# A change to a kernel

A Trainium2 kernel in raw Bass. Each change is traced through the code before it is run; then its result is given, and at the end why.

## The inputs

From the reference program:

~~~python
kernel_name = 'mk_macaron_d1_jaxref_r4_1d248c'
_drawn_inputs = setup_inputs
def setup_inputs(seed: int=0):
    np.random.seed(seed)
    _w = jnp.asarray
    def _L0_attn_setup():
        import jax, jax.numpy as jnp
        import numpy as np
        import math
        B, S, D = (4, 512, 256)
        H = 16
        HD = D // H
        DL = 64
        LAMBDA_DECAY = 0.01
        key = jax.random.key(seed)
        ks = jax.random.split(key, 8)
        sc = lambda fan_in: 1.0 / math.sqrt(fan_in)
        return {'x': jax.random.normal(ks[0], (B, S, D), dtype=jnp.float32), 'W_q': jax.random.normal(ks[1], (D, D), dtype=jnp.float32) * sc(D), 'W_k': jax.random.normal(ks[2], (D, D), dtype=jnp.float32) * sc(D), 'W_v': jax.random.normal(ks[3], (D, D), dtype=jnp.float32) * sc(D), 'W_o': jax.random.normal(ks[4], (D, D), dtype=jnp.float32) * sc(D), 'W_down_kv': jax.random.normal(ks[5], (D, DL), dtype=jnp.float32) * sc(D), 'W_up_k': jax.random.normal(ks[6], (DL, D), dtype=jnp.float32) * sc(DL), 'W_up_v': jax.random.normal(ks[7], (DL, D), dtype=jnp.float32) * sc(DL)}
    _L0_attn_in = _L0_attn_setup()
    def _L0_ffn_setup():
        import jax, jax.numpy as jnp
        import numpy as np
        EMBED = 256
        NUM_EXPERTS = 8
        TOP_K = 2
        key = jax.random.key(seed)
        ks = jax.random.split(key, 6)
        scale = EMBED ** (-0.5)
        return {'x': jax.random.normal(ks[0], (4, 1024, EMBED), jnp.float32), 'router_w': jax.random.normal(ks[1], (EMBED, NUM_EXPERTS), jnp.float32) * scale, 'router_b': jnp.zeros((NUM_EXPERTS,), jnp.float32), 'we_gate': jax.random.normal(ks[2], (NUM_EXPERTS, EMBED, EMBED), jnp.float32) * scale, 'we_up': jax.random.normal(ks[3], (NUM_EXPERTS, EMBED, EMBED), jnp.float32) * scale, 'we_down': jax.random.normal(ks[4], (NUM_EXPERTS, EMBED, EMBED), jnp.float32) * scale}
    _L0_ffn_in = _L0_ffn_setup()
    _d = {'L0_attn_x': _L0_attn_in['x'], 'L0_attn_W_q': _L0_attn_in['W_q'], 'L0_attn_W_k': _L0_attn_in['W_k'], 'L0_attn_W_v': _L0_attn_in['W_v'], 'L0_attn_W_o': _L0_attn_in['W_o'], 'L0_attn_W_down_kv': _L0_attn_in['W_down_kv'], 'L0_attn_W_up_k': _L0_attn_in['W_up_k'], 'L0_attn_W_up_v': _L0_attn_in['W_up_v'], 'L0_ffn_router_w': _L0_ffn_in['router_w'], 'L0_ffn_router_b': _L0_ffn_in['router_b'], 'L0_ffn_we_gate': _L0_ffn_in['we_gate'], 'L0_ffn_we_up': _L0_ffn_in['we_up'], 'L0_ffn_we_down': _L0_ffn_in['we_down']}
    _x0 = _d['L0_attn_x']
    _d['L0_attn_x'] = jax.random.normal(jax.random.fold_in(jax.random.key(seed), 1), (16, 1024, 256), dtype=_x0.dtype)
    del _x0
    return _d
def setup_inputs(seed=0):
    import zlib
    import numpy as np
    out = dict(_drawn_inputs(seed))
    spreads = {'L0_ffn_router_b': (0.0, 0.1)}
    factors = {}
    for name, (base, spread) in spreads.items():
        noise = np.random.default_rng([zlib.crc32(name.encode()), seed]).standard_normal(out[name].shape)
        drawn = base * np.exp(spread * noise) if base else spread * noise
        out[name] = jnp.asarray(drawn.astype(out[name].dtype))
    for name, factor in factors.items():
        out[name] = (out[name] * factor).astype(out[name].dtype)
    return out
~~~

## The kernel

This version passes the check below. Parts that the changes do not touch are left out, as marked.

~~~python
import concourse.bass as bass
from concourse import mybir
from contextlib import ExitStack
import numpy as np
F32 = mybir.dt.float32
BF16 = mybir.dt.bfloat16
F32R = mybir.dt.float32r
I32 = mybir.dt.int32
U32 = mybir.dt.uint32
ACT = mybir.ActivationFunctionType
ALU = mybir.AluOpType
AX = mybir.AxisListType
D = 256
# ... lines 14 to 17 left out
E = 8
B = 16
# ... lines 20 to 22 left out
NBLK = 272
# ... lines 24 to 27 left out
        self.engine, self.met = engine, {}
    def wait_ge(self, sem, n):
        if n > self.met.get(id(sem), 0):
            self.met[id(sem)] = n
            self.engine.wait_ge(sem, n)
class Signal:
    def __init__(self, sem, base):
        self.sem, self.base = sem, base
    def at(self, n):
        return self.sem, (self.base + n if n > 0 else 0)
class Signals:
    def __init__(self, nc, ctx):
        self.nc, self.ctx, self.sems, self.value = nc, ctx, {}, {}
    def new(self, name, total):
        if name not in self.sems:
            self.sems[name] = self.ctx.enter_context(self.nc.semaphore(name))
            self.value[name] = 0
        s = Signal(self.sems[name], self.value[name])
        self.value[name] += total
        return s
# ... lines 48 to 53 left out
        self.sem, self.n = sem, 0
    def end(self, instruction):
        instruction.then_inc(self.sem, 1)
        self.n += 1
        return self.sem, self.n
def fence(w, ends):
    for sem, n in ends:
# ... lines 61 to 73 left out
            self.P, self.EX, self.M = sb("P", [128, NT, 2]), sb("EX", [128, NT, 2]), sb("M", [128, NT, 2])
            self.first, self.fin = sb("first", [128, self.NR]), sb("fin", [128, self.NR])
class Moe:
    XB, Z, NX, NYB, CBF = 8, 4, 8, 6, 3
    def __init__(self, nc, sig, NT, xin, out, xs, ys, cst, w, begin, tag, tables=None, routes=None):
        self.nc, self.NT, self.NG, self.begin, self.xs, self.ys = nc, NT, NT // 4, begin, xs, ys
        self.cst, self.wt, self.tables, self.routed = cst, w, tables, routes is not None
# ... lines 81 to 105 left out
            self.P, self.EX, self.M = sb("P", [128, NT, 2]), sb("EX", [128, NT, 2]), sb("M", [128, NT, 2])
# ... lines 107 to 124 left out
        self.loaded = sig.new("m_loaded", 16 * (3 if self.routed else 8))
# ... lines 126 to 139 left out
        self.rows, self.gate_diff, self.gate_exp, self.gates = (
            sig.new("m_" + n, 1) for n in ("rows", "gate_diff", "gate_exp", "gates"))
# ... lines 142 to 156 left out
    def route_memory(self, sb):
        NT, Z, XB = self.NT, self.Z, self.XB
        self.xT = sb("xT", [128, Z, 2, 512])
        self.st, self.mv = sb("st", [128, Z, 4, 6]), sb("mv", [128, Z, 4, 2])
        self.ve, self.sq, self.rs = sb("ve", [128, Z, 4]), sb("sq", [128, Z, 4]), sb("rs", [128, Z, 4])
# ... lines 162 to 182 left out
    def sync(self, e, w):
        XB, NG, NX, NYB, NB = self.XB, self.NG, self.NX, self.NYB, self.NB
        fence(w, self.begin)
        for dst, src in ((self.ident[:], self.cst["ident"]), (self.misc[:], self.cst["misc"]), (self.jf[:], self.cst["jf"])):
            e.dma_start(dst, src).then_inc(self.loaded.sem, 16)
        def load(g):
            w.wait_ge(*self.scattered[g % XB].at(128 * (g // XB)))
            e.dma_start(self.X[:, g % XB], self.xv[g]).then_inc(self.x_in[g % XB].sem, 16)
# ... lines 191 to 196 left out
        else:
            for dst, src in ((self.trif[:], self.cst["tri"]), (self.rw[:], self.wt["rw"].rearrange("(k p) n -> p k n", p=128)),
                             (self.rb[:], self.wt["rb"].rearrange("(o n) -> o n", o=1).to_broadcast([128, E]))):
                e.dma_start(dst, src).then_inc(self.loaded.sem, 16)
# ... lines 201 to 211 left out
        for x in range(self.NR):
            r = e.value_load(self.padi[0:1, x:x + 1], min_val=0, max_val=self.NR * self.CAP - 128)
            e.dma_start(self.xs[bass.ds(r, 128), :], self.zero[:]).then_inc(self.padded.sem, 16)
# ... lines 215 to 222 left out
        def xload(j):
            w.wait_ge(*self.xg_turned.at(j - NX + 1))
            r = e.value_load(self.tabR[0:1, j:j + 1], min_val=0, max_val=self.NR * self.CB - 1)
            e.dma_start(self.xg[:, j % NX], self.xs[bass.ds(r * 128, 128), :]).then_inc(self.xg_in[j % NX].sem, 16)
        def combine(groups, q):
            fetch, _add, store = self.stage(groups, q)
            for g in store:
                w.wait_ge(*self.added.at(g + 1))
# ... lines 231 to 236 left out
        for j in range(NB + 2):
            if j >= 2:
                w.wait_ge(*self.y_taken.at(j - 1))
                e.dma_start(self.ys[128 * (j - 2):128 * (j - 1), :], self.yb[:, (j - 2) % NYB]).then_inc(self.y_out[(j - 2) % NYB].sem, 16)
            if j == 4 and self.tables:
                w.wait_ge(*self.rows.at(1))
                e.dma_start(self.tables[0], self.yi[:]).then_inc(self.loaded.sem, 16)
                w.wait_ge(*self.gates.at(1))
                e.dma_start(self.tables[1], self.G[:]).then_inc(self.loaded.sem, 16)
# ... lines 246 to 255 left out
    def tensor(self, e, w, bank):
        NG, NB, Z = self.NG, self.NB, self.Z
        fence(w, self.begin)
        w.wait_ge(*self.loaded.at(48 if self.routed else 96))
        for g in range(0 if self.routed else NG + 4):
            if 0 <= (i := g - 2) < NG:
                z, xb = i % Z, i % self.XB
                w.wait_ge(*self.normed.at(i + 1))
# ... lines 264 to 332 left out
    def scalar(self, e, w, bank):
# ... lines 334 to 360 left out
        for j in range(NB + 2):
# ... lines 362 to 370 left out
            if j >= 2:
# ... lines 372 to 374 left out
                e.activation(self.yb[:, i % self.NYB], bank[6 + i % 2][:, 0:D], ACT.Copy).then_inc(self.y_taken.sem, 1)
    def vector(self, e, w, bank, own):
# ... lines 377 to 381 left out
        w.wait_ge(*self.loaded.at(48 if self.routed else 96))
# ... lines 383 to 389 left out
        for g in range(0 if self.routed else NG + 4):
            if 0 <= (i := g - 4) < NG:
# ... lines 392 to 397 left out
                e.tensor_tensor(base[:, 1 - zb], base[:, zb], rkb[:, 32:40], ALU.add).then_inc(self.rk_taken.sem, 1)
# ... lines 399 to 412 left out
                e.tensor_copy(self.idx[:, xb], self.P[:, 4 * i:4 * i + 4, :]).then_inc(self.placed.sem, 1)
            if 0 <= (i := g - 3) < NG:
                z = i % Z
                w.wait_ge(*self.logits.at(i + 1))
                e.tensor_tensor(self.lg[:, z], bank[4 + i % 2][:, 0:32].rearrange("p (t e) -> p t e", t=4),
                                self.rb[:].rearrange("p (o e) -> p o e", o=1).to_broadcast([128, 4, E]), ALU.add).then_inc(self.lg_taken.sem, 1)
# ... lines 419 to 433 left out
                e.tensor_tensor(self.O[:, z], self.OH[:, z, :, 0, :], self.OH[:, z, :, 1, :], ALU.add).then_inc(self.picked.sem, 1)
            if 0 <= (i := g - 1) < NG:
                z, xb = i % Z, i % self.XB
                sq, rs, ve = self.sq[:, z, :], self.rs[:, z, :], self.ve[:, z, :]
# ... lines 438 to 451 left out
                ins.then_inc(self.normed.sem, 1)
            if g < NG:
                z, xb = g % Z, g % self.XB
                w.wait_ge(*self.x_in[xb].at(16 * (g // self.XB + 1)))
# ... lines 456 to 461 left out
                e.tensor_scalar_add(self.ve[:, z, :], self.mv[:, z, :, 1], EPS).then_inc(self.var.sem, 1)
# ... lines 463 to 509 left out
        def split_x(j):
            w.wait_ge(*self.xg_hi.at(j + 1))
            w.wait_ge(*self.gu_done.at(j - 2))
            e.tensor_tensor(self.xgT[:, j % 3, 1], bank[j % 2][:, 0:256], self.xgT[:, j % 3, 0].bitcast(F32), ALU.subtract).then_inc(self.xg_lo.sem, 1)
        def add(groups, q):
            for g in self.stage(groups, q)[1]:
                z = g % self.CBF
                w.wait_ge(*self.xc_in[z].at(16 * (g // self.CBF + 1)))
                w.wait_ge(*self.y_in[z].at(128 * (g // self.CBF + 1)))
# ... lines 519 to 524 left out
                ins.then_inc(self.added.sem, 1)
        split_x(0)
        split_x(1)
        for j in range(NB + 2):
            if j < NB:
                w.wait_ge(*self.silu.at(j + 1))
                w.wait_ge(*self.h_turned.at(j - 1))
                e.tensor_tensor(self.hb[:, j % 2], self.sg[:, j % 2], bank[2 + j % 2][:, 256:512], ALU.mult).then_inc(self.h_done.sem, 1)
            if j == 4:
                self.results(e, w, own)
            if 1 <= j < NB + 1:
# ... lines 536 to 540 left out
                e.tensor_tensor(self.hT[:, i % 2, 1], bank[4 + i % 2][:, 0:256], self.hT[:, i % 2, 0].bitcast(F32), ALU.subtract).then_inc(self.h_split.sem, 1)
# ... lines 542 to 551 left out
    def split_weight(self, e, w, i):
        dst = self.shares[i][1]
        w.wait_ge(*self.w_hi.at(i + 1))
        e.tensor_tensor(dst[1], self.wst[:, i % 4], dst[0].bitcast(F32), ALU.subtract).then_inc(self.w_lo.sem, 1)
    def results(self, e, w, own):
        P, T1, G = self.P, self.T1, self.G
# ... lines 558 to 565 left out
        e.tensor_copy(self.yi[:], P[:]).then_inc(self.rows.sem, 1)
        e.tensor_tensor(G[:, :, 1], self.M[:, :, 1], self.M[:, :, 0], ALU.subtract).then_inc(self.gate_diff.sem, 1)
# ... lines 568 to 572 left out
        e.tensor_tensor(G[:, :, 1], G[:, :, 1], G[:, :, 0], ALU.mult).then_inc(self.gates.sem, 1)
    def gpsimd(self, e, w):
# ... lines 575 to 583 left out
        def gather(groups, q, blocks):
            for g in self.stage(groups, q)[0]:
# ... lines 586 to 588 left out
                w.wait_ge(*self.rows.at(1))
                w.wait_ge(*self.added.at(g - self.CBF + 1))
                for t in range(4):
                    for k in range(2):
                        e.indirect_dma_start(
                            self.Y[:, z, 2 * t + k, :], None, self.ys[0:128 * blocks, :],
                            bass.IndirectOffsetOnAxis(ap=self.yi[:, 4 * g + t, k:k + 1], axis=0)).then_inc(self.y_in[z].sem, 16)
# ... lines 596 to 604 left out
class Attention:
    NS, NP, LEAD, DIAG = 3, 4, 4, 7
    ORDER = (0, 1, 2, 3, 7, 4, 5, 6)
    def __init__(self, nc, sig, x0, ys, tables, x1, x2, parts, mdram, xs, routes, cst, w, begin):
        self.xs, self.routes = xs, routes
        self.nc, self.x0, self.ys, self.tables, self.x1, self.x2 = nc, x0, ys, tables, x1, x2
# ... lines 611 to 617 left out
        self.P, self.Sd = sb("P", [128, NP, S]), sb("Sd", [128, 4, 8, 128])
        self.V = sb("V", [128, 2, 8, H, 17])
        self.XR, self.xT, self.lat = sb("XR", [128, 8, D]), sb("xT", [128, 2, S]), sb("lat", [DL, S])
        self.qs = sb("qs", [128, 2, 2, 512])
        self.pt = sb("pt", [128, 2, 3, 2, 512], BF16)
# ... lines 623 to 628 left out
        self.wq, self.wk, self.wo = sb("wq", [128, 2, D]), sb("wk", [128, 2, D]), sb("wo", [128, 2, D])
        self.wd, self.wuk, self.wuv = sb("wd", [128, 2, DL]), sb("wuk", [DL, D]), sb("wuv", [DL, D])
# ... lines 631 to 633 left out
        self.st, self.mv = sb("st", [128, 6]), sb("mv", [128, 8, 2])
        self.ve, self.sq, self.rs, self.half = sb("ve", [128, 8]), sb("sq", [128, 8]), sb("rs", [128, 8]), sb("half", [128, 8])
# ... lines 636 to 638 left out
        self.RX, self.rxT = sb("RX", [128, 2, 2, D]), sb("rxT", [128, 2, 256])
# ... lines 640 to 642 left out
        self.rst, self.rmv = sb("rst", [128, 2, 6]), sb("rmv", [128, 2, 2])
        self.rve, self.rsq, self.rrs = sb("rve", [128, 2]), sb("rsq", [128, 2]), sb("rrs", [128, 2])
        self.lg, self.m8, self.i8 = sb("lg", [128, 2, E]), sb("m8", [128, 2, 8]), sb("i8", [128, 2, 8], U32)
        self.OH, self.O = sb("OH", [128, 2, 2, E]), sb("O", [128, 2, E], BF16)
# ... lines 647 to 652 stand in the diff
        self.loaded, self.x_in = sig.new("a_loaded", 16 * 15), sig.new("a_x_in", 48 * B)
        self.y_in, self.x1_out = sig.new("a_y_in", 256 * B), sig.new("a_x1_out", 16 * B)
        self.m_out, self.parts_out = sig.new("a_m_out", 16 * NPAIR), sig.ring("a_parts_out", [96 * 4 * B] * 2)
        self.stacked = sig.ring("a_stacked", [144 * n for n in shares_of(NPAIR, NS)])
        self.m_rows = sig.ring("a_m_rows", [64 * n for n in shares_of(NPAIR, NS)])
        self.res_in, self.res_out = sig.ring("a_res_in", [32 * B] * 2), sig.ring("a_res_out", [32 * B] * 2)
        self.ones_set, self.v_ones, self.v_zero = (sig.new("a_" + n, 1) for n in ("ones_set", "v_ones", "v_zero"))
        self.w_ready = sig.new("a_w_ready", 2)
        self.added, self.var, self.normed = (sig.new("a_" + n, B * k) for n, k in (("added", 2), ("var", 1), ("normed", 1)))
        self.part_hi, self.part_lo = (sig.new("a_" + n, 16 * B) for n in ("part_hi", "part_lo"))
        self.filled, self.taken = sig.new("a_filled", len(self.unit)), sig.new("a_taken", len(self.unit))
        self.s_filled, self.s_read = sig.new("a_s_filled", 34 * NPAIR + 20 * B), sig.new("a_s_read", 34 * NPAIR + 20 * B)
        self.shifted = sig.new("a_shifted", 2 * NPAIR)
        self.m_max = sig.new("a_m_max", NPAIR)
        self.weighed, self.ou_copied = sig.new("a_weighed", 8 * NPAIR), sig.new("a_ou_copied", NPAIR)
        self.spread = sig.new("a_spread", B)
        self.r_consts = sig.new("a_r_consts", 1)
        self.r_var, self.r_normed, self.r_logits, self.r_picked = (sig.new("a_r_" + n, 4 * B) for n in ("var", "normed", "logits", "picked"))
        self.r_scattered = sig.ring("a_r_scattered", [64 * 2 * B] * 2)
    def order(self):
        NPAIR, LEAD = self.NPAIR, self.LEAD
        yield from (("weight", 0), ("weight", 1), ("weight", 2))
        yield from (i for i in self.gather_order(0) if i)
        gather, units = [(b, self.gather_order(b)) for b in range(1, B)], [(b, self.unit_order(b)) for b in range(B)]
        begun, late, outs, route, after, split = set(), [], [], [], [], None
# ... lines 678 to 683 left out
        def routing():
            for unit in list(route):
                for item in unit[1]:
                    if item is None:
                        break
                    yield item
                else:
                    route.remove(unit)
        for item in units[0][1]:
            if item:
# ... lines 694 to 699 stand in the diff
            p, kb = divmod(s, 8)
            if kb == 0 and 2 <= p + 2 < NPAIR:
                while units and units[0][0] <= (p + 2) // 8 and (p + 2 >= 4 or units[0][0]):
                    while gather and gather[0][0] <= units[0][0]:
                        yield from advance(gather)
                    yield from advance(units)
# ... lines 706 to 717 left out
            if after and after[0][0] <= s:
                split = after.pop(0)[1]
                yield from (("mturn", split), ("sub", 2 * split))
# ... lines 721 to 732 left out
            yield from routing()
            for _ in range(2 if s < 48 else 1):
                if gather and gather[0][0] - 1 in begun:
                    yield from advance(gather)
# ... lines 737 to 743 stand in the diff
                yield ("W", wp, wk)
                if wk == 7:
                    late.append((wp, self.norm_order(wp)))
        for _p, items in late:
            for item in items:
                if item:
                    yield item
                    outs.append((B - 1, self.out_order(B - 1)))
        for _b, items in outs:
            for item in items:
                if item is None:
                    yield from routing()
# ... lines 756 to 759 left out
        while route:
            yield from routing()
    def gather_order(self, b):
        if b == 0:
            yield ("load", 0)
        for half in range(2):
# ... lines 766 to 768 left out
            for k in range(2):
                yield from (("add", b, half, k), None)
        yield ("keep", b)
        yield None
        for t in range(8):
            yield from (("stats", b, t), None)
        yield from (("var", b), None, ("newton", b), None)
        for t in range(8):
            yield ("center", b, t)
# ... lines 778 to 780 left out
        for ch in range(2):
            yield from (("turn", b, ch), None)
        if b + 1 < B:
            yield ("load", b + 1)
    def unit_order(self, b):
        for ch in range(2):
# ... lines 787 to 800 stand in the diff
        for t2 in range(4):
            yield ("res", b, t2)
            if t2 % 2 == 0:
                yield from (None, ("oturn", b, t2 // 2), None)
            yield from (None, ("out", b, t2), None, ("store", b, t2), None, None, None, None)
    def route_order(self, b, t2):
        for kind, n in (("r_stats", 1), ("r_newton", 1), ("r_center", 2), ("r_turn", 3), ("r_logits", 2), ("r_pick", 2), ("r_rank", 3), ("r_place", 2)):
            yield from (*[None] * n, (kind, b, t2))
    def number(self):
        self.unit, self.s_unit, z = {}, {}, 0
        for item in self.plan:
            if item[0] in ("project", "mturn", "norm", "out", "r_logits", "r_rank"):
# ... lines 813 to 816 left out
                self.s_unit["scores", *item[1]] = z - 1
            if item[0] in ("weight", "turn", "latent", "values", "oturn", "r_turn"):
                self.unit[item] = len(self.unit)
            if item[0] == "step" and item[2]:
# ... lines 821 to 826 stand in the diff
        return self.taken.at(self.unit[item] + 1)
    def m_parts(self, p):
        return self.s_taken("mturn", p)
    def s_full(self, *item):
        return self.s_filled.at(self.s_unit[item] + 1)
# ... lines 832 to 854 left out
        return out
    def sync(self, e, w):
        NS, wt, cst = self.NS, self.w, self.cst
# ... lines 858 to 863 stand in the diff
                         (self.wuv[:], wt["upv"]), (self.wo[:], fold(wt["o"])),
                         (self.trif[:], cst["tri"]), (self.misc[:], cst["misc"]), (self.rw[:], fold(wt["rw"])),
                         (self.rb[:], wt["rb"].rearrange("(o n) -> o n", o=1).to_broadcast([128, E]))):
            e.dma_start(dst, src).then_inc(self.loaded.sem, 16)
        for kind, *at in self.plan:
            if kind == "load":
                b = at[0]
# ... lines 871 to 886 stand in the diff
                w.wait_ge(*self.part_lo.at(2 * (8 * b + i) + 2))
                for c in range(3):
                    for v in range(2):
                        dst = self.parts[b % 2, of, 8 * hf:8 * hf + 8, c, :, v, 512 * ch:512 * ch + 512]
                        e.dma_start(dst, self.pt[:, i % 2, c, v, :]).then_inc(self.parts_out[i % 2].sem, 16)
            if kind == "stack":
                p = at[0]
# ... lines 894 to 900 stand in the diff
                qd, kd = self.qst[:, 2 * s:2 * s + 2], self.kst[:, 2 * s:2 * s + 2]
                for c, (r0, r1) in enumerate(((0, 3), (3, 5), (5, 6))):
                    for r in range(r0, r1):
# ... lines 904 to 915 left out
            if kind == "res":
                b, t2 = at
                w.wait_ge(*self.x1_out.at(16 * (b + 1)))
# ... lines 919 to 921 left out
                            self.x1[b, 256 * t2:256 * t2 + 256].rearrange("(t p) d -> p t d", p=128)).then_inc(self.res_in[t2 % 2].sem, 16)
            if kind == "store":
                b, t2 = at
# ... lines 925 to 930 stand in the diff
        fence(w, self.begin)
        w.wait_ge(*self.loaded.at(240))
        w.wait_ge(*self.w_ready.at(2))
# ... lines 934 to 953 left out
        for item in self.plan:
# ... lines 955 to 971 left out
            if kind == "turn":
                b, ch = at
                w.wait_ge(*self.normed.at(b + 1))
                for k in range(2):
                    for t in range(4):
                        ins = e.transpose(to[:, 512 * k + 128 * t:512 * k + 128 * t + 128], self.XR[:, 4 * ch + t, 128 * k:128 * k + 128], self.ident[:])
                ins.then_inc(self.filled.sem, 1)
            if kind == "latent":
                b, ch = at
                w.wait_ge(*self.result("weight", 2))
                w.wait_ge(*self.result("turn", b, ch))
                for k in range(2):
                    ins = e.matmul(to[0:DL, 0:512], self.wkv[:, k, :], self.xT[:, k, 512 * ch:512 * ch + 512], start=(k == 0), stop=(k == 1))
# ... lines 985 to 996 stand in the diff
                else:
                    w.wait_ge(*self.result("latent", b, ch))
                    ins = e.matmul(of, self.wuk[:, 128 * hf:128 * hf + 128], self.lat[:, sl], start=True, stop=True)
                ins.then_inc(self.s_filled.sem, 1)
            if kind == "values":
# ... lines 1002 to 1029 left out
            if kind == "r_rank":
                b, t2 = at
                of = bank[z % 3]
# ... lines 1033 to 1050 left out
            if kind == "oturn":
                b, ch = at
# ... lines 1053 to 1077 left out
            if kind == "W":
                p, kb = at
                b = p // 8
                w.wait_ge(*self.result("values", b, 3))
# ... lines 1082 to 1091 left out
    def scalar(self, e, w, ps, bank):
# ... lines 1093 to 1095 left out
        for item in self.plan:
            kind, *at = item
            if item in self.unit:
                a = self.unit[item]
                of = slot[a % 2]
                w.wait_ge(*self.filled.at(a + 1))
            if kind == "weight" and at[0] < 2:
                e.activation(self.wT.rearrange("p (j i q) -> p j i q", j=2, i=2)[:, :, at[0], :],
                             of[:, 0:256].rearrange("p (j q) -> p j q", j=2), ACT.Copy).then_inc(self.taken.sem, 1)
            if kind == "weight" and at[0] == 2:
                e.activation(self.wkv[:], of[:, 0:128].rearrange("p (k n) -> p k n", k=2), ACT.Copy).then_inc(self.taken.sem, 1)
            if kind == "turn":
# ... lines 1108 to 1114 stand in the diff
                b, ch = at
                if b:
                    w.wait_ge(*self.full("values", b - 1, 3))
                e.activation(self.lat[:, 512 * ch:512 * ch + 512], of[0:DL, 0:512], ACT.Copy).then_inc(self.taken.sem, 1)
            if kind == "cast":
                b, i, c = at
                j = 8 * b + i
                w.wait_ge(*(self.part_lo.at(2 * j + 1) if c else self.s_taken("project", b, i)))
                w.wait_ge(*self.parts_out[j % 2].at(96 * (j // 2)))
                e.activation(self.pt[:, j % 2, c], self.qs[:, i % 2], ACT.Copy).then_inc(self.part_hi.sem, 1)
            if kind == "values":
# ... lines 1126 to 1128 left out
                e.activation(self.V[:, b % 2, 2 * t2:2 * t2 + 2, :, 0:16], of[:, 0:512].rearrange("p (t h d) -> p t h d", t=2, h=H), ACT.Copy).then_inc(self.taken.sem, 1)
            if kind == "r_turn":
# ... lines 1131 to 1134 left out
                e.activation(self.rxT[:].rearrange("p k t -> p (k t)"), of[:, 0:512], ACT.Copy).then_inc(self.taken.sem, 1)
            if kind == "oturn":
                b, ch = at
                if ch or b:
                    w.wait_ge(*self.s_full("out", b if ch else b - 1, 1 if ch else 3))
                e.activation(self.OF[:], of.rearrange("p (k t) -> p k t", k=2), ACT.Copy).then_inc(self.taken.sem, 1)
            if kind == "step" and at[1]:
                p, kb = at[1]
                for hh in (1, 0):
# ... lines 1144 to 1146 left out
                    e.activation(self.P[:, i % NP, :], slot[a % 2], ACT.Exp).then_inc(self.taken.sem, 1)
            if kind == "W" and at[1] == 7:
                p = at[0]
                w.wait_ge(*self.weighed.at(8 * p + 8))
                w.wait_ge(*(self.s_full("norm", p - 2) if p >= 2 else self.result("weight", 2)))
                e.activation(self.Ou[:, p % 2], bank[3], ACT.Copy).then_inc(self.ou_copied.sem, 1)
    def vector(self, e, w, ps, bank, own):
        XR, ve, mv = self.XR, self.ve, self.mv
# ... lines 1155 to 1158 left out
        w.wait_ge(*self.loaded.at(240))
# ... lines 1160 to 1162 left out
        k = own.end(e.tensor_scalar_mul(first[:], self.misc[:, 0:NR], float(self.routes.CAP)))
        w.wait_ge(*k)
        based = own.end(e.tensor_copy(base[:, 0, :], first[:, 0:E]))
        e.tensor_tensor(self.wk[:], self.wk[:], self.wv, ALU.add).then_inc(self.w_ready.sem, 1)
# ... lines 1167 to 1175 stand in the diff
                w.wait_ge(*k)
                last = own.end(e.bn_aggr(mv[:, t, :], self.st[:]))
            if kind == "var":
                w.wait_ge(*last)
                e.tensor_scalar_add(ve[:], mv[:, :, 1], EPS).then_inc(self.var.sem, 1)
            if kind == "step" and at[0]:
                p, o = at[0]
                for hh in range(2):
                    for u in range(2):
                        of = bank[z % 3].rearrange("p (b k) -> p b k", k=128)
                        z += 1
                        w.wait_ge(*self.s_filled.at(z))
                        if o == self.DIAG:
                            if p >= 2:
                                w.wait_ge(*self.full("T", p - 2, 7, hh))
                            for t in range(4):
                                ins = e.tensor_tensor_reduce(self.Sd[:, (2 * p + hh) % 4, 4 * u + t, :], of[:, t], self.Dm[:], 1.0, LOWEST, ALU.mult, ALU.max,
                                                             accum_out=self.mab[:, 1, 8 * hh + 4 * u + t:8 * hh + 4 * u + t + 1])
                            ins.then_inc(self.s_read.sem, 1)
                        else:
                            w.wait_ge(*self.m_max.at(p - 1))
                            e.tensor_reduce(self.mx[:, p % 2, hh, 8 * o + 4 * u:8 * o + 4 * u + 4], of, op=ALU.max, axis=AX.X).then_inc(self.s_read.sem, 1)
# ... lines 1198 to 1206 left out
            if kind == "mturn":
                p = at[0]
                of, mp = bank[z % 3], self.mp[:, p % 2]
                m, rest = of[0:16, 0:128], of[0:16, 128:256]
# ... lines 1211 to 1219 left out
                e.scalar_tensor_tensor(mp[:, 2], rest, -1.0, mp[:, 1], ALU.mult, ALU.subtract).then_inc(self.s_read.sem, 1)
# ... lines 1221 to 1232 left out
            if kind == "r_logits":
                b, t2 = at
                of = bank[z % 3][:, 0:2 * E].rearrange("p (t e) -> p t e", t=2)
# ... lines 1236 to 1245 left out
            if kind == "r_rank":
                b, t2 = at
                u = 4 * b + t2
                of, rk, pr = bank[z % 3], bank[z % 3][:, 4 * E:6 * E], bank[z % 3][:, 8 * E:12 * E].rearrange("p (t k e) -> p t k e", t=2, k=2)
# ... lines 1250 to 1259 left out
                e.tensor_reduce(self.routes.P[:, 8 * b + 2 * t2:8 * b + 2 * t2 + 2, :], pr, op=ALU.add, axis=AX.X).then_inc(self.s_read.sem, 1)
# ... lines 1261 to 1267 left out
            if kind == "project":
                b, i = at
                of, ch = bank[z % 3], i % 2
                z += 1
                w.wait_ge(*self.s_filled.at(z))
                w.wait_ge(*self.part_lo.at(2 * (8 * b + i - 1)))
# ... lines 1274 to 1276 left out
            if kind == "norm":
                p = at[0]
                b, h = p // 8, 32 * (p % 8)
                of = bank[z % 3]
# ... lines 1281 to 1287 left out
                k = own.end(e.reciprocal(self.rc[:], of.rearrange("p (t c x) -> p t c x", t=4, c=4)[:, :, :, 16]))
                w.wait_ge(*k)
                for qh in range(2):
                    ins = e.tensor_tensor(self.OT[:, b % 2, 4 * qh:4 * qh + 4, h:h + 32].rearrange("p t (h x) -> p t h x", h=2), on[:, :, :, qh, 0:16],
                                          self.rc[:].rearrange("p t (h q) -> p t h q", q=2)[:, :, :, qh:qh + 1].to_broadcast([128, 4, 2, 16]), ALU.mult)
                ins.then_inc(self.s_read.sem, 1)
            if kind == "out":
                b, t2 = at
                u = 4 * b + t2
                of = bank[z % 3]
                z += 1
                w.wait_ge(*self.s_filled.at(z))
                w.wait_ge(*self.res_in[t2 % 2].at(16 * (u // 2 + 1)))
                w.wait_ge(*self.res_out[t2 % 2].at(16 * (u // 2)))
                w.wait_ge(*self.r_normed.at(u - 1))
                e.tensor_tensor(self.ob[:, t2 % 2], of, self.res[:, t2 % 2], ALU.add).then_inc(self.s_read.sem, 1)
# ... lines 1304 to 1323 stand in the diff
                x = self.XR[:, 4 * half:4 * half + 4]
                got = own.end(e.tensor_tensor(y, y, self.gab[:, 4 * half:4 * half + 4, k:k + 1].to_broadcast([128, 4, D]), ALU.mult))
                w.wait_ge(*got)
                ins = e.tensor_tensor(x, x, y, ALU.add)
                if k:
                    ins.then_inc(self.added.sem, 1)
                else:
                    w.wait_ge(*own.end(ins))
            if kind == "newton":
                b = at[0]
                rs, sq, ve = self.rs[:], self.sq[:], self.ve[:]
                w.wait_ge(*self.var.at(b + 1))
                k = own.end(e.tensor_tensor(rs, ve, self.half[:], ALU.pow))
                w.wait_ge(*k)
                k = own.end(e.tensor_tensor(sq, rs, rs, ALU.mult))
                w.wait_ge(*k)
                k = own.end(e.tensor_tensor(sq, sq, ve, ALU.mult))
                w.wait_ge(*k)
# ... lines 1342 to 1355 stand in the diff
                e.tensor_tensor(pt[:, j % 2, 2] if c else self.qs[:, i % 2], self.qs[:, i % 2], pt[:, j % 2, c], ALU.subtract).then_inc(self.part_lo.sem, 1)
            if kind == "r_newton":
                b, t2 = at
                u = 4 * b + t2
                rs, sq, ve = self.rrs[:], self.rsq[:], self.rve[:]
                w.wait_ge(*self.r_var.at(u + 1))
                k = own.end(e.tensor_tensor(rs, ve, self.half[:, 0:2], ALU.pow))
                w.wait_ge(*k)
                k = own.end(e.tensor_tensor(sq, rs, rs, ALU.mult))
                w.wait_ge(*k)
                k = own.end(e.tensor_tensor(sq, sq, ve, ALU.mult))
                w.wait_ge(*k)
                k = own.end(e.tensor_scalar(sq, sq, -0.5, 1.5, ALU.mult, ALU.add))
                w.wait_ge(*k)
                r_spread = own.end(e.tensor_tensor(rs, rs, sq, ALU.mult))
            if kind == "r_center":
# ... lines 1372 to 1375 left out
                for t in range(2):
                    ins = e.tensor_scalar(self.RX[:, u % 2, t, :], self.ob[:, t2 % 2, 256 * t:256 * t + 256], self.rmv[:, t, 0:1], self.rrs[:, t:t + 1], ALU.subtract, ALU.mult)
                ins.then_inc(self.r_normed.sem, 1)
            if kind == "r_pick":
# ... lines 1380 to 1385 stand in the diff
                e.tensor_copy(self.routes.M[:, tt, :], self.m8[:, :, 0:2])
                k = own.end(e.tensor_copy(self.routes.EX[:, tt, :], self.i8[:, :, 0:2]))
                w.wait_ge(*k)
# ... lines 1389 to 1392 left out
                e.tensor_tensor(self.O[:], self.OH[:, :, 0, :], self.OH[:, :, 1, :], ALU.add).then_inc(self.r_picked.sem, 1)
            if kind == "r_place":
# ... lines 1395 to 1398 left out
                w.wait_ge(*own.end(e.tensor_copy(self.idx[:, u % 2], self.routes.P[:, 8 * b + 2 * t2:8 * b + 2 * t2 + 2, :])))
                for t in range(2):
                    for c in range(2):
                        e.indirect_dma_start(self.xs, bass.IndirectOffsetOnAxis(ap=self.idx[:, u % 2, t, c:c + 1], axis=0),
                                             self.RX[:, u % 2, t, :], None).then_inc(self.r_scattered[u % 2].sem, 16)
            if kind == "sub":
# ... lines 1405 to 1408 left out
                e.tensor_tensor(sd, sd, self.m[:, p % 2, 8 * hh:8 * hh + 8].rearrange("p (t o) -> p t o", o=1).to_broadcast([128, 8, 128]),
                                ALU.subtract).then_inc(self.shifted.sem, 1)
# ... lines 1411 to 1424 left out
def program(nc, a, cst, out):
    x, wq, wk, wv, wo, wdn, wuk, wuv, rw, rb, eg, eu, ed = a
    NT = B * S // 128
    with ExitStack() as ctx:
# ... lines 1429 to 1433 left out
        ys = nc.dram_tensor("ys", [NBLK * 128, D], F32).ap()
        parts = nc.dram_tensor("parts", [2, 2, H, 3, HD, 2, S], BF16).ap()
        mdram = nc.dram_tensor("mdram", [2, 3, 2, 8, 128], BF16).ap()
        tables = [nc.dram_tensor(f"table{i}", [128, NT, 2], dt).ap() for i, dt in enumerate((U32, F32))]
# ... lines 1438 to 1441 left out
        sig = Signals(nc, ctx)
        own = Steps(ctx.enter_context(nc.semaphore("dve_steps")))
# ... lines 1444 to 1498 left out
~~~

## The check

Each version is built for the chip and then run in the instruction-level simulator with its race detector on. The run must end, and the outputs must be finite and agree with the reference within bounds. A version can fail by a data race, a semaphore race, a deadlock, NaN or inf, wrong values, a read of memory that it has not written, or a refusal by the build. The simulator fills memory that was never written with NaN and refuses most reads of bytes that still belong to an earlier tile. The race detector takes semaphore waits and drains, with what follows from them, as order. Queue order serves between TensorE's matmuls and transposes, except in the row-tile case below; on another engine it does not order a compute instruction's write after an earlier compute instruction's read, whatever the distance. It also counts as data races, when nothing orders them, two engines on one PSUM bank and 32-partition quadrant, reads included; two matmuls from different row tiles of one tiling mode into one bank and quadrant; and two Pool instructions in which different Q7 cores both read or both write the same 16 partitions, the cores being counted from each operand's start partition. A wait on an engine's compute instruction covers its earlier compute instructions. Most reads of SBUF or PSUM bytes last written under another tensor's name are refused, padding included.

## Change 1, to the kernel above

~~~diff
--- before.py
+++ after.py
@@ -647,6 +647,7 @@
         self.idx = sb("idx", [128, 2, 2, 2], U32)
         self.yib, self.gab = sb("yib", [128, 8, 2], U32), sb("gab", [128, 8, 2])
         self.rows = self.xT[:].rearrange("p k (t d) -> p (k t) d", d=D)
+        self.rows2 = self.P[:, 0:2].rearrange("p a (r d) -> p (a r) d", d=D)
         ctx.close()
         self.plan = list(self.order())
         self.number()
@@ -694,6 +695,11 @@
                 yield item
             if item == ("send", 0, 3):
                 break
+        for item in units[0][1]:
+            if item:
+                yield item
+            if item == ("values", 0, 3):
+                break
         for p in range(2):
             yield ("stack", p)
         for s in range(-8 - LEAD, 8 * NPAIR + 2):
@@ -737,7 +743,7 @@
                 if units and s >= 64 * units[0][0] - 76 and not (gather and gather[0][0] <= units[0][0]):
                     for item in advance(units):
                         yield item
-                        if item[0] == "project" and item[2] == 5:
+                        if item[0] == "project" and item[2] == (3 if item[1] else 5):
                             begun.add(item[1])
             if 0 < s <= 8 * NPAIR:
                 wp, wk = divmod(s - 1, 8)
@@ -787,14 +793,17 @@
             yield from (("latent", b, ch), None)
         for i in range(8):
             yield from (("project", b, i), None, ("cast", b, i, 0), None, ("rest", b, i, 0))
-            if i % 4:
+            if i and (i != 4 or b):
                 yield ("send", b, i - 1)
             yield from (None, None, ("cast", b, i, 1), None, ("rest", b, i, 1), None)
-            if i == (5 if b else 3):
+            if i == (7 if b else 3):
                 for t2 in range(4):
-                    yield from (("values", b, t2), None)
-            if i % 4 == 3:
-                yield from (None, ("send", b, i))
+                    yield ("values", b, t2)
+                    if t2 == 2:
+                        yield ("send", b, i)
+                    yield None
+        if not b:
+            yield ("send", b, 7)
     def norm_order(self, p):
         yield from (None, ("norm", p))
     def out_order(self, b):
@@ -821,6 +830,12 @@
                 p, kb = item[2]
                 for hh in (1, 0):
                     self.unit["T", p, kb, hh] = len(self.unit)
+    def projection(self, b, i):
+        return (i // 4, i // 2 % 2, i % 2) if b else (i // 2 % 2, i // 4, i % 2)
+    def by_vector(self, b, i, c):
+        return b == 0 and i < 4
+    def turned_read(self, b):
+        return self.s_full("project", b, 3 if b else 5)
     def full(self, *item):
         return self.filled.at(self.unit[item] + 1)
     def result(self, *item):
@@ -858,6 +873,7 @@
         fence(w, self.begin)
         def fold(a):
             return a.rearrange("(k p) n -> p k n", p=128)
+        self.load_batch(e, 0)
         for dst, src in ((self.ident[:], cst["ident"]), (self.decay[:, 0], cst["decn"]), (self.decay[:, 1], cst["decp"]),
                          (self.Dm[:], cst["dm"]), (self.wq[:], fold(wt["q"])), (self.wk[:], fold(wt["k"])),
                          (self.wv, fold(wt["v"])), (self.wd[:], fold(wt["down"])), (self.wuk[:], wt["upk"]),
@@ -871,16 +887,14 @@
                 if b:
                     w.wait_ge(*self.full("turn", b - 1, 1))
                     w.wait_ge(*self.added.at(2 * b))
-                e.dma_start(self.XR[:], self.x0[b].rearrange("(t p) d -> p t d", p=128)).then_inc(self.x_in.sem, 16)
-                e.dma_start(self.yib[:], self.tables[0][:, 8 * b:8 * b + 8, :]).then_inc(self.x_in.sem, 16)
-                e.dma_start(self.gab[:], self.tables[1][:, 8 * b:8 * b + 8, :]).then_inc(self.x_in.sem, 16)
+                    self.load_batch(e, b)
             if kind == "keep":
                 b = at[0]
                 w.wait_ge(*self.added.at(2 * b + 2))
                 e.dma_start(self.x1[b].rearrange("(t p) d -> p t d", p=128), self.XR[:]).then_inc(self.x1_out.sem, 16)
             if kind == "send":
                 b, i = at
-                hf, of, ch = i // 4, i // 2 % 2, i % 2
+                of, hf, ch = self.projection(b, i)
                 if b >= 2:
                     for s in range(NS):
                         w.wait_ge(*self.stacked[s].at(144 * len(range(s, 8 * (b - 1), NS))))
@@ -894,7 +908,7 @@
                 b, s = p // 8, p % NS
                 w.wait_ge(*self.ones_set.at(1))
                 for i in range(2):
-                    w.wait_ge(*self.parts_out[i].at(96 * (4 * b + (4 if p % 8 >= 4 else 2))))
+                    w.wait_ge(*self.parts_out[i].at(96 * (4 * b + (2 if p < 4 else 4))))
                 w.wait_ge(*self.ended(p - NS))
                 src, done = self.parts[b % 2], self.stacked[s].sem
                 h = 2 * (p % 8)
@@ -925,6 +939,10 @@
                 w.wait_ge(*self.s_taken("out", b, t2))
                 e.dma_start(self.x2[b, 256 * t2:256 * t2 + 256].rearrange("(t p) d -> p t d", p=128),
                             self.ob[:, t2 % 2].rearrange("p (t d) -> p t d", t=2)).then_inc(self.res_out[t2 % 2].sem, 16)
+    def load_batch(self, e, b):
+        e.dma_start(self.XR[:], self.x0[b].rearrange("(t p) d -> p t d", p=128)).then_inc(self.x_in.sem, 16)
+        e.dma_start(self.yib[:], self.tables[0][:, 8 * b:8 * b + 8, :]).then_inc(self.x_in.sem, 16)
+        e.dma_start(self.gab[:], self.tables[1][:, 8 * b:8 * b + 8, :]).then_inc(self.x_in.sem, 16)
     def tensor(self, e, w, ps, bank):
         NS, NP, V = self.NS, self.NP, bank[3]
         slot = (ps[:, 2048:3072], ps[:, 3072:4096])
@@ -985,12 +1003,12 @@
                 ins.then_inc(self.filled.sem, 1)
             if kind == "project":
                 b, i = at
-                hf, of_k, ch = i // 4, i // 2 % 2, i % 2
+                keys, hf, ch = self.projection(b, i)
                 sl = slice(512 * ch, 512 * ch + 512)
                 w.wait_ge(*self.s_read.at(z - 2))
                 of = bank[z % 3]
                 z += 1
-                if not of_k:
+                if not keys:
                     w.wait_ge(*self.result("turn", b, ch))
                     for k in range(2):
                         ins = e.matmul(of, self.wq[:, k, 128 * hf:128 * hf + 128], self.xT[:, k, sl], start=(k == 0), stop=(k == 1))
@@ -1108,7 +1126,7 @@
                 b, ch = at
                 w.wait_ge(*self.added.at(2 * b + 2))
                 if b:
-                    w.wait_ge(*self.s_full("project", b - 1, 5))
+                    w.wait_ge(*self.turned_read(b - 1))
                     w.wait_ge(*self.full("latent", b - 1, 1))
                 e.activation(self.xT[:, :, 512 * ch:512 * ch + 512], of.rearrange("p (k t) -> p k t", k=2), ACT.Copy).then_inc(self.taken.sem, 1)
             if kind == "latent":
@@ -1167,9 +1185,34 @@
         e.tensor_scalar_mul(self.wq[:], self.wq[:], 1.0 / 16.0).then_inc(self.w_ready.sem, 1)
         last, z = None, 0
         for kind, *at in self.plan:
+            if kind == "add" and not at[0]:
+                _b, half, k = at
+                rows = (self.rows2 if half else self.rows).rearrange("p (t k) d -> p t k d", k=2)
+                w.wait_ge(*self.x_in.at(48))
+                w.wait_ge(*self.y_in.at(128 * (half + 1)))
+                if k:
+                    w.wait_ge(*last)
+                for t in range(4):
+                    ins = e.scalar_tensor_tensor(XR[:, 4 * half + t], rows[:, t, k], self.gab[:, 4 * half + t, k:k + 1], XR[:, 4 * half + t], ALU.mult, ALU.add)
+                if k:
+                    ins.then_inc(self.added.sem, 1)
+                else:
+                    last = own.end(ins)
+            if kind == "center" and not at[0]:
+                _b, t = at
+                w.wait_ge(*self.spread.at(1))
+                w.wait_ge(*self.x1_out.at(16))
+                ins = e.tensor_scalar(XR[:, t, :], XR[:, t, :], mv[:, t, 0:1], self.rs[:, t:t + 1], ALU.subtract, ALU.mult)
+                if t == 7:
+                    ins.then_inc(self.normed.sem, 1)
+            if kind == "rest" and self.by_vector(*at):
+                b, i, c = at
+                j = 8 * b + i
+                w.wait_ge(*self.part_hi.at(2 * j + c + 1))
+                e.tensor_tensor(self.pt[:, j % 2, 2] if c else self.qs[:, i % 2], self.qs[:, i % 2], self.pt[:, j % 2, c], ALU.subtract).then_inc(self.part_lo.sem, 1)
             if kind == "stats":
                 b, t = at
-                w.wait_ge(*self.added.at(2 * b + 2))
+                w.wait_ge(*self.added.at(2 * b + (2 if b or t >= 4 else 1)))
                 if t:
                     w.wait_ge(*last)
                 k = own.end(e.bn_stats(self.st[:], XR[:, t, :]))
@@ -1304,20 +1347,21 @@
     def gpsimd(self, e, w, own):
         fence(w, self.begin)
         pt = self.pt
-        w.wait_ge(*self.loaded.at(240))
         w.wait_ge(*own.end(e.memset(self.half[:], -0.5)))
         for kind, *at in self.plan:
             if kind == "gather":
                 b, half, t = at
+                rows = self.rows if b or not half else self.rows2
                 w.wait_ge(*self.x_in.at(48 * (b + 1)))
-                w.wait_ge(*self.added.at(2 * b + half))
                 if b:
-                    w.wait_ge(*self.s_full("project", b - 1, 5))
+                    w.wait_ge(*self.added.at(2 * b + half))
+                if b:
+                    w.wait_ge(*self.turned_read(b - 1))
                     w.wait_ge(*self.full("latent", b - 1, 1))
                 for k in range(2):
-                    e.indirect_dma_start(self.rows[:, 2 * t + k, :], None, self.ys,
+                    e.indirect_dma_start(rows[:, 2 * t + k, :], None, self.ys,
                                          bass.IndirectOffsetOnAxis(ap=self.yib[:, 4 * half + t, k:k + 1], axis=0)).then_inc(self.y_in.sem, 16)
-            if kind == "add":
+            if kind == "add" and at[0]:
                 b, half, k = at
                 w.wait_ge(*self.y_in.at(128 * (2 * b + half + 1)))
                 y = self.rows.rearrange("p (t k) d -> p t k d", k=2)[:, :, k]
@@ -1342,14 +1386,14 @@
                 k = own.end(e.tensor_scalar(sq, sq, -0.5, 1.5, ALU.mult, ALU.add))
                 w.wait_ge(*k)
                 e.tensor_tensor(rs, rs, sq, ALU.mult).then_inc(self.spread.sem, 1)
-            if kind == "center":
+            if kind == "center" and at[0]:
                 b, t = at
                 w.wait_ge(*self.spread.at(b + 1))
                 w.wait_ge(*self.x1_out.at(16 * (b + 1)))
                 ins = e.tensor_scalar(self.XR[:, t, :], self.XR[:, t, :], self.mv[:, t, 0:1], self.rs[:, t:t + 1], ALU.subtract, ALU.mult)
                 if t == 7:
                     ins.then_inc(self.normed.sem, 1)
-            if kind == "rest":
+            if kind == "rest" and not self.by_vector(*at):
                 b, i, c = at
                 j = 8 * b + i
                 w.wait_ge(*self.part_hi.at(2 * j + c + 1))
@@ -1380,6 +1424,7 @@
                 b, t2 = at
                 u = 4 * b + t2
                 tt = slice(8 * b + 2 * t2, 8 * b + 2 * t2 + 2)
+                w.wait_ge(*self.loaded.at(240))
                 w.wait_ge(*self.r_logits.at(u + 1))
                 if u:
                     w.wait_ge(*self.s_taken("r_rank", (u - 1) // 4, (u - 1) % 4))
~~~

### Trace

1. Hunks in order.
   - `rows2`: a view of `P[:, 0:2]`, 2 x 1024 floats taken as 8 rows of 256.
   - `order()`: batch 0's unit generator is also driven to `("values", 0, 3)` before the first stacks. `begun` for later batches now triggers at project 3.
   - `unit_order`: sends and values move.
   - `projection`, `by_vector` and `turned_read`: new index helpers.
   - sync: `load_batch(e, 0)` is issued ahead of the 15 constant loads. `send` uses the new mapping, and the `stack` count for `parts_out` changes.
   - tensor and scalar: the new mapping and `turned_read`.
   - vector: takes batch 0's `add`, `center` and the first four projections' `rest`. `stats` waits on a smaller count for t < 4.
   - gpsimd: loses the wait `loaded.at(240)` at the top and, for batch 0, the `added` wait in `gather`. Half 1 of batch 0 gathers into `rows2`. `r_pick` gains the `loaded` wait.

2. Loads. `load_batch` issues three DMAs, 48 on `x_in`. The plan's `("load", 0)` now issues nothing, and b >= 1 still issues 48 each, so `x_in` ends at 48 * B as declared. The constants still add 15 * 16 = 240. The early load follows `fence(w, self.begin)`, as the old one did. This closes.

3. Plan. Does the second loop over `units[0][1]` lose items? It resumes the object that the first loop left after `("send", 0, 3)`. For b = 0, i = 3 the sequence is values 0, values 1, values 2, send 3, values 3, so the resumed loop stops after values 3. Sends for b = 0: i = 1, 2, 3 give 0, 1, 2; the values block gives 3; i = 5, 6, 7 give 4, 5, 6; the tail gives 7. For b = 1: i = 1..7 give 0..6, and send 7 stands in the values block at i = 7. Each send appears once and in order.

4. Mapping. For b = 0, `projection` gives of = i // 2 % 2 and hf = i // 4, the old formula. For b >= 1, of = i // 4, so projections 0..3 are queries and the last reader of `xT` among them is 3, which is what `turned_read` names. For b = 0 the queries are 0, 1, 4, 5, so 5 is right. In `stack`, pairs 0..3 (all b = 0) need half 0, which is sends 0..3, two per `parts_out` slot. All other pairs wait for four per slot, which is the whole batch. This closes.

5. `part_lo` now has two incrementing engines. Can Pool's `rest(0, 4, 0)` raise it before Vector's `rest(0, 3, 1)` has? Pool waits for `part_hi` 9, which comes from `cast(0, 4, 0)`. That cast waits on `s_taken("project", 0, 4)`, a Vector instruction placed after `rest(0, 3, 1)` in the plan. A wait on an engine's compute instruction covers its earlier compute instructions, so the eighth increment is in first. Ordered.

6. Operands of the new Vector work. `scalar_tensor_tensor` reads `rows[:, t, k]` [128, 256], the scalar `gab` [128, 1] and `XR` [128, 256], all SBUF from partition 0. The k = 1 pass waits `last` from k = 0. `center` waits `spread.at(1)` and `x1_out.at(16)`, so `rs` is final and the store of `XR` has been read out. `stats` for t < 4 waits `added.at(1)`, which covers rows 0..3 of `XR`. Legal and ordered.

7. `rows2` against the later Exp writes into `P`. The Exp follows scores, which follow `turn`, whose copy on ScalarE waits `added.at(2)`. That increment comes from the last Vector read of `rows2`. Closed in that direction. Whether another view such as `self.wv` sits in `P` is in lines left out.

8. The gathers of batch 0. Each item runs two `indirect_dma_start(...)` with `.then_inc(self.y_in.sem, 16)`. Half 0 has t = 0..3, eight DMAs, 128. Half 1 has eight more, 128, on the same `y_in.sem`. Before the change, `w.wait_ge(*self.added.at(2 * b + half))` made half 1 wait for `added` = 1, that is, until half 0's 128 had been seen and its rows added. Now that line stands under `if b:`. For b = 0 the gather's only wait is `x_in.at(48)`, already met when half 0 began, and Pool skips `add` because of `if kind == "add" and at[0]`. What keeps half 1's gathers from being in flight with half 0's?

9. Nothing printed does. Pool's other batch-0 items between the halves, if any, put no wait on `y_in` or `added` there; the `stats`, `var` and `keep` items come after both halves in `gather_order`. So up to 16 DMAs, 256 increments, share the one semaphore.

10. The consumer is Vector's `w.wait_ge(*self.y_in.at(128 * (half + 1)))`. At half 0 it waits for 128. Seven finished gathers of half 0 (112) plus 16 early increments of the eighth and of half 1's gathers give 128, while `rows[:, 7]`, say, has not landed. Partial increments from several transfers can fill it as well. The separate buffer `rows2` removes the overwrite hazard but not this count.

11. Does the queue order the two halves? All are issued from GpSimd. The Trainium skill's DMA page states that two DMAs through the same engine are not ordered in their writes, and that when two in flight share one semaphore a threshold wait can pass before the earlier has landed. It asks for one semaphore per in-flight slot. The check too takes only semaphore waits and drains as order here. So the wait for 128 can be met by different increments, and the read of `rows` behind it is not ordered after half 0's writes.

12. Do later trips repeat it? At b = 1, half 0 waits `added.at(2)` and half 1 waits `added.at(3)`, each after the previous 128 was consumed, so waits at 384 and 512 have one set of increments each. The wait at 256 for b = 0, half 1 is the total of everything issued by then and is sound. Only the wait at 128 is open.

13. The dropped `loaded.at(240)` on Pool: batch-0 work printed there uses `yib`, covered by `x_in`, and `half`, its own memset. `r_pick` waits for the constants itself. Closed as far as the lines show.

14. Weighing. The mixed count on `y_in` is present on every schedule in which half 1 is issued without waiting, which the code now always allows. It lies near the start of the attention phase. It shows as a wait that different increments can meet; the unordered read of `rows` follows from it and would be the next class. The forecast is a semaphore race at the Vector wait for `y_in` = 128 of batch 0.

Verdict before the run: it fails with a semaphore race (chance of passing: 6 in 100).

### Result

The version failed with a semaphore race.

~~~text
SemaphoreRace: DVE (I-30408) waits for semaphore $170 a_y_in >= 128, which can be met by Pool (I-113030) (incremented it to 16), Pool (I-113033) (incremented it to 32), Pool (I-113036) (incremented it to 48), Pool (I-113039) (incremented it to 64), Pool (I-113042) (incremented it to 80), Pool (I-113045) (incremented it to 96), Pool (I-113048) (incremented it to 112), Pool (I-113051) (incremented it to 128) and also by Pool (I-113054) (incremented it to 144), Pool (I-113057) (incremented it to 160), Pool (I-113060) (incremented it to 176), Pool (I-113063) (incremented it to 192), Pool (I-113066) (incremented it to 208), Pool (I-113069) (incremented it to 224), Pool (I-113072) (incremented it to 240), Pool (I-113075) (incremented it to 256): on hardware the wait may pass after either.
~~~

## Trying a fix

Steps 8 to 11 found this fault. DVE's wait `a_y_in` >= 128 counts batch 0's eight half-0 gathers, 16 to 128; Pool's half-1 gathers, 144 to 256, can meet it too. Half 1 needs its own semaphore, which keeps both halves in flight; later `y_in` counts drop by 128.

~~~diff
--- before.py
+++ after.py
@@ -653,5 +653,6 @@
         self.number()
         self.loaded, self.x_in = sig.new("a_loaded", 16 * 15), sig.new("a_x_in", 48 * B)
-        self.y_in, self.x1_out = sig.new("a_y_in", 256 * B), sig.new("a_x1_out", 16 * B)
+        self.y_in, self.x1_out = sig.new("a_y_in", 256 * B - 128), sig.new("a_x1_out", 16 * B)
+        self.y2_in = sig.new("a_y2_in", 128)
         self.m_out, self.parts_out = sig.new("a_m_out", 16 * NPAIR), sig.ring("a_parts_out", [96 * 4 * B] * 2)
         self.stacked = sig.ring("a_stacked", [144 * n for n in shares_of(NPAIR, NS)])
@@ -1190,5 +1191,5 @@
                 rows = (self.rows2 if half else self.rows).rearrange("p (t k) d -> p t k d", k=2)
                 w.wait_ge(*self.x_in.at(48))
-                w.wait_ge(*self.y_in.at(128 * (half + 1)))
+                w.wait_ge(*(self.y2_in if half else self.y_in).at(128))
                 if k:
                     w.wait_ge(*last)
@@ -1353,4 +1354,5 @@
                 b, half, t = at
                 rows = self.rows if b or not half else self.rows2
+                landed = self.y_in if b or not half else self.y2_in
                 w.wait_ge(*self.x_in.at(48 * (b + 1)))
                 if b:
@@ -1361,8 +1363,8 @@
                 for k in range(2):
                     e.indirect_dma_start(rows[:, 2 * t + k, :], None, self.ys,
-                                         bass.IndirectOffsetOnAxis(ap=self.yib[:, 4 * half + t, k:k + 1], axis=0)).then_inc(self.y_in.sem, 16)
+                                         bass.IndirectOffsetOnAxis(ap=self.yib[:, 4 * half + t, k:k + 1], axis=0)).then_inc(landed.sem, 16)
             if kind == "add" and at[0]:
                 b, half, k = at
-                w.wait_ge(*self.y_in.at(128 * (2 * b + half + 1)))
+                w.wait_ge(*self.y_in.at(128 * (2 * b + half)))
                 y = self.rows.rearrange("p (t k) d -> p t k d", k=2)[:, :, k]
                 x = self.XR[:, 4 * half:4 * half + 4]
~~~

Each wait for 128 now counts one half's eight gathers. Batch 1 adds to `y_in` only after `added` 2, behind both Vector waits, and its halves wait for 256 and 384. The declared totals, 256 * B - 128 and 128, match what is issued. One more semaphore is used. The main risk is a fault hidden so far, such as `self.wv`, whose place is not printed, sharing `P` with `rows2`. A pass is more likely than not. Chance of passing: 72 in 100.

The patched version passed the check.

The pass confirms that counting each half on its own semaphore removes the race, and the check found no second fault behind it; the patched version was not run on a chip. The patch cures the fault and gives up one semaphore, no overlap. "Half 1 needs its own semaphore" is too strong: waiting for `y_in` at 256 before either half's add would also do, but would hold half 0's adds for half 1's gathers.

## Why change 1 failed

A wait for part of a count is sound only while one set of increments can supply it. The Trainium skill's DMA page gives the reason: transfers in flight together may finish in any order. Before the change Pool itself waited for `y_in` at 128 in `add`, and then for `added` at 1, before it issued half 1's gathers; this ordered half 1's increments after the wait that they must not meet. The change moved batch 0's `add` to Vector and dropped the `added` wait, so neither was left on Pool.

A chip would be exposed too: by that page Vector could read rows of `self.rows` that have not landed.

The trace in hindsight. The forecast was right, and steps 8 to 11 decided it. The result settles step 9's doubt about Pool items between the halves, which rested on left-out lines of `gather_order`: the message names all eight of half 1's increments as able to meet the wait. Step 12's reading that only the 128 wait is open fits the message, which names no other; the patched version keeps b >= 1 on `y_in` behind the `added` wait, and it passed. Step 7 left the other views in `P` to lines left out; the pass showed no fault there.

To carry over. When a change lets two groups of DMAs that share a counting semaphore be in flight together, check that any wait on a partial count still has one possible set of increments; a separate destination buffer does not supply that.
